# A change to a kernel

A Trainium2 kernel in Tile for eight cores. Each change is traced through the code before it is run; then its result is given, and at the end why.

## The reference

~~~python
import numpy as np
import jax
import jax.numpy as jnp
def _softmax(x, axis=-1):
    return jax.nn.softmax(x, axis=axis)
def _gelu(x):
    return jax.nn.gelu(x, approximate=True)
def _silu(x):
    return jax.nn.silu(x)
def _sigmoid(x):
    return jax.nn.sigmoid(x)
def _layernorm(x, axis=-1, eps=1e-05):
    m = jnp.mean(x, axis=axis, keepdims=True)
    v = jnp.var(x, axis=axis, keepdims=True)
    return (x - m) / jnp.sqrt(v + eps)
def _scatter_add(tgt, idx, src, axis=0):
    return tgt.at[idx].add(src)
def _segment_sum(src, seg, n):
    return jax.ops.segment_sum(src, seg, n)
kernel_name = 'mk_adj_resnorm_d1_adj_r2_d9d0b1'
def setup_float32(seed: int=0):
    np.random.seed(seed)
    _w = jnp.asarray
    def _rec_inputs():
        import jax
        import jax.numpy as jnp
        _gk = jax.random.key(0)
        x = -0.0005207 + 1.001 * jax.random.normal(jax.random.fold_in(_gk, 1), (8192, 128), jnp.float32)
        _a = jax.random.bernoulli(jax.random.fold_in(_gk, 2), 0.000488281, (8192, 8192))
        _a = jnp.logical_or(_a, jnp.swapaxes(_a, -1, -2))
        _a = jnp.logical_or(_a, jnp.eye(8192, dtype=bool))
        _af = _a.astype(jnp.float32)
        adj = _af
        return (x, adj)
    x, adj = _rec_inputs()
    def _L0_gnn_setup():
        import jax, jax.numpy as jnp
        import numpy as np
        NEG_INF = -9000000000000000.0
        NEG_SLOPE = 0.2
        key = jax.random.key(0)
        k1, k2, k3, k4 = jax.random.split(key, 4)
        N, d_in, d_out = (4096, 128, 128)
        x = jax.random.normal(k1, (N, d_in), dtype=jnp.float32)
        adj = jax.random.randint(k2, (N, N), 0, 2).astype(jnp.float32)
        W = jax.random.normal(k3, (d_in, d_out), dtype=jnp.float32) * (1.0 / np.sqrt(d_in))
        a = jax.random.normal(k4, (2 * d_out,), dtype=jnp.float32) * (1.0 / np.sqrt(2 * d_out))
        return {'x': x, 'adj': adj, 'W': W, 'a': a}
    _L0_gnn_all = _L0_gnn_setup()
    _L0_gnn_in = {k: v for k, v in _L0_gnn_all.items() if k in ('W', 'a')}
    del _L0_gnn_all
    return {'x': x, 'adj': adj, 'L0_gnn_W': _L0_gnn_in['W'], 'L0_gnn_a': _L0_gnn_in['a']}
def reference_float32(x, adj, L0_gnn_W, L0_gnn_a):
    import jax
    import jax.numpy as jnp
    def _L0_gnn_ref(x, adj, W, a):
        import jax, jax.numpy as jnp
        import numpy as np
        NEG_INF = -9000000000000000.0
        NEG_SLOPE = 0.2
        d_out = W.shape[1]
        Wh = x @ W
        e_src = Wh @ a[:d_out]
        e_dst = Wh @ a[d_out:]
        e = jax.nn.leaky_relu(e_src[:, None] + e_dst[None, :], NEG_SLOPE)
        N = Wh.shape[0]
        mask = (adj > 0) | jnp.eye(N, dtype=bool)
        e = jnp.where(mask, e, NEG_INF)
        alpha = jax.nn.softmax(e, axis=1)
        h = alpha @ Wh
        return h
    x = _layernorm(x + _L0_gnn_ref(x, adj, L0_gnn_W, L0_gnn_a), axis=-1)
    return x
_drawn_inputs = setup_float32
def setup_float32(seed=0):
    import zlib
    import numpy as np
    out = dict(_drawn_inputs(seed))
    spreads = {}
    factors = {}
    for name, (base, spread) in spreads.items():
        noise = np.random.default_rng([zlib.crc32(name.encode()), seed]).standard_normal(out[name].shape)
        drawn = base * np.exp(spread * noise) if base else spread * noise
        out[name] = jnp.asarray(drawn.astype(out[name].dtype))
    for name, factor in factors.items():
        out[name] = (out[name] * factor).astype(out[name].dtype)
    return out
def setup_inputs():
    return {k: jnp.asarray(v).astype(jnp.bfloat16) for k, v in setup_float32(0).items()}
def reference(**inputs):
    out = reference_float32(**{k: v.astype(jnp.float32) for k, v in inputs.items()})
    return jax.tree.map(lambda v: v.astype(jnp.bfloat16), out)
~~~

## The kernel

This version passes the check below.

~~~python
from concourse import bass, mybir
from concourse.libnrt import PhysicalAddress, get_dma_mask_from_physical, logical_to_physical_core_id
BF = mybir.dt.bfloat16
F32 = mybir.dt.float32
Alu = mybir.AluOpType
Act = mybir.ActivationFunctionType
AX = mybir.AxisListType
ENG = mybir.EngineType
D = 128
R = 1024
RT = R // 128
U = 32
NP = 4
PC = 2
NO = RT // PC
LIM = 40.0
LOGK = -40.0
TCLIP = 100.0
RCLAMP = 2.718281828 ** (0.8 * LIM + 0.5 + LOGK)
def input_shard_spec():
    return {"adj": (("core_a", "core_b", "hbm"), None), "x": (("core_a", "core_b", "hbm"), None)}
def kernel(tc, ins, outs):
    nc = tc.nc
    x, adj, W, a = ins["x"], ins["adj"], ins["L0_gnn_W"], ins["L0_gnn_a"]
    out = outs[0]
    SYNC = mybir.DependencyInfo(mybir.DependencyClass.Sync, mybir.DependencyReason.DATA)
    LAG = 4
    order, nb = [], 0
    for c in range(16):
        order.append((0, c))
        if c not in (4, 7, 10, 13):
            order.append((1, nb))
            nb += 1
    order += [(1, c) for c in range(nb, 16)]
    batches = [[u, u + 1] for u in range(0, 32, 2)]
    POOL_UNITS = {1, 4, 6, 9, 11, 14, 16, 18, 21, 23, 25}
    NBUF = 13
    with (
        tc.sbuf_pool(name="const", bufs=1) as cp,
        tc.sbuf_pool(name="adjp", bufs=NBUF) as ap_,
        tc.sbuf_pool(name="work", bufs=3) as wp,
        tc.psum_pool(name="psum", bufs=1) as pp,
        tc.manual_schedule(),
    ):
        def const(name, shape, dtype=F32):
            return cp.tile(shape, dtype, name=name)
        x_own = const("x_own", [128, RT, D], BF)
        w_sb = const("w_sb", [128, D], BF)
        a_sb = const("a_sb", [128, 2, D], BF)
        ident = const("ident", [128, 128], BF)
        ident_f = const("ident_f", [128, 128])
        zero = const("zero", [128, 512], BF)
        eps = const("eps", [128, 1])
        ones = const("ones", [128, 1], BF)
        logk = const("logk", [128, 1])
        prod = const("prod", [128, 2, D])
        wa = const("wa", [128, 2])
        wa4 = const("wa4", [128, 4], BF)
        wlo = const("wlo", [128, 2])
        wsb = const("wsb", [128, 2, 128], BF)
        wmean = const("wmean", [128, 1])
        wc = const("wc", [128, D], BF)
        xT = [const(f"xT{al}", [128, 2, 64, 4], BF) for al in range(2)]
        xTn = [xT[n // 4][:].rearrange("d h q t -> d (h q t)")[:, n % 4 * 128:n % 4 * 128 + 128] for n in range(RT)]
        xTo = [xT[al][:].rearrange("d h q t -> d t (h q)") for al in range(2)]
        xw_own = [const(f"xw_own{k}", [128, 2, D], BF) for k in range(NP)]
        xw = const("xw", [128, NP, 8, 2, D], BF)
        t_own = const("t_own", [128, RT])
        c_own = const("c_own", [128, RT])
        tcol = const("tcol", [128, 8, RT])
        s_own = const("s_own", [128, RT])
        ts0 = const("ts0", [128, RT, 4])
        rb = const("rb", [128, 2, 2, 256], BF)
        b_col = const("b_col", [128, 8, RT])
        adjd = const("adjd", [128, RT], BF)
        ro = const("ro", [128, RT])
        bo = const("bo", [128, RT])
        nod = const("nod", [128, RT])
        dfix = const("dfix", [128, RT])
        dg = const("dg", [128, RT, 128], BF)
        rec = const("rec", [128, D + 1])
        every = const("every", [128, 8, RT, D], BF)
        y_all = const("y_all", [128, RT, D], BF)
        xc = const("xc", [128, RT, D])
        xs = const("xs", [128, RT])
        xm = const("xm", [128, RT])
        zs = const("zs", [128, RT, 2, 64])
        v = const("v", [128, RT, D])
        vj = const("vj", [128, PC, D], BF)
        ss = const("ss", [128, RT])
        tclip = const("tclip", [128, RT])
        sq = const("sq", [128, 8, RT])
        okp = const("okp", [128, 1])
        okb = const("okb", [128, 1], BF)
        cnt = const("cnt", [1, 1], mybir.dt.int32)
        rstd = const("rstd", [128, RT])
        rs = const("rs", [128, RT])
        nc.sync.dma_start(out=x_own[:].rearrange("p (a t) d -> p a t d", a=2), in_=x[:, :].rearrange("(a p t) d -> p a t d", a=2, t=4))
        nc.scalar.dma_start(out=w_sb[:], in_=W[:, :])
        nc.sync.dma_start(out=a_sb[:], in_=a[:].rearrange("(o k d) -> o k d", o=1, k=2).to_broadcast([128, 2, D]))
        adj_v = adj[:, :].rearrange("(a p t) (r k j) -> p a t k r j", a=2, t=4, r=8, k=NP)
        adj_t = []
        def load_adj(after=None, part=None):
            u = len(adj_t) - (part == 1)
            if part != 1:
                adj_t.append(ap_.tile([128, 4, 2, 256], BF, name="at"))
            at = adj_t[u]
            al, c = order[u]
            k, r = c // 4, c % 4 * 2
            i = slice(0, 2) if part is None else slice(part, part + 1)
            ld = nc.sync.dma_start(out=at[:, :, i], in_=adj_v[:, al, :, k, r:r + 2, :][:, :, i])
            if after is not None:
                tc.add_manual_dep(ld.ins, after.ins.name, SYNC, reason="behind the exchange")
        for _ in range(2):
            load_adj()
        load_adj(part=0)
        pid = nc.sync.partition_id()
        nc.gpsimd.memset(ident[:], 1.0)
        nc.gpsimd.affine_select(out=ident[:], in_=ident[:], pattern=[[-1, 128]], compare_op=Alu.is_equal,
                                fill=0.0, base=0, channel_multiplier=1)
        nc.vector.memset(zero[:], 0.0)
        nc.vector.memset(logk[:], LOGK)
        nc.vector.memset(eps[:], 1e-5)
        nc.vector.memset(ones[:], 1.0)
        nc.vector.tensor_copy(ident_f[:], ident[:])
        zT = [pp.tile([128, 512], F32, name=f"zT{al}") for al in range(2)]
        sc = zT[0][:, 0:RT * 4].rearrange("p (n k) -> p n k", k=4)
        for _ in range(6):
            nc.tensor.matmul(zT[1][:, :], zero[:, 0:128], zero[:], start=True, stop=True)
        nc.vector.tensor_tensor(prod[:], a_sb[:], w_sb[:].rearrange("p (o d) -> p o d", o=1).to_broadcast([128, 2, D]),
                                Alu.mult)
        nc.vector.tensor_reduce(out=wa[:], in_=prod[:], axis=AX.X, op=Alu.add)
        ptx = [pp.tile([128, 2, 8, 128], BF, name="pta", bufs=3) for _ in range(2)]
        for h in range(2):
            for k in range(4):
                nc.tensor.transpose(ptx[h][:, 0, k, :], x_own[:, h * 4 + k, :], ident[:])
        nc.scalar.activation(vj[:, 0, :], w_sb[:], Act.Copy, accum_out=wmean[:])
        nc.vector.tensor_copy(xTo[0], ptx[0][:, 0, 0:4])
        nc.scalar.copy(xTo[1], ptx[1][:, 0, 0:4])
        nc.gpsimd.tensor_copy(wa4[:, 0:2], wa[:])
        nc.gpsimd.tensor_tensor(wlo[:], wa[:], wa4[:, 0:2], Alu.subtract)
        nc.gpsimd.tensor_copy(wa4[:, 2:4], wlo[:])
        nc.scalar.mul(wmean[:], wmean[:], -1.0 / D)
        nc.scalar.activation(wc[:], w_sb[:], Act.Identity, bias=wmean[:])
        for n in range(RT):
            nc.tensor.matmul(sc[:, n, :], xTn[n], wa4[:], start=True, stop=True)
        for k in range(2):
            nc.vector.tensor_scalar(wsb[:, k, :], zero[:, 0:128], wa4[:, 2 * k:2 * k + 1], None, Alu.add)
        nc.vector.tensor_copy(ts0[:], sc)
        t_inst = nc.vector.tensor_tensor(t_own[:], ts0[:, :, 1], ts0[:, :, 3], Alu.add)
        nc.vector.tensor_scalar(tclip[:], t_own[:], TCLIP, -TCLIP, Alu.min, Alu.max)
        nc.scalar.activation(c_own[:], tclip[:], Act.Exp, scale=0.2)
        pw = pp.tile([128, 2, 4, D], F32, name="pta", bufs=3)
        sbc = pp.tile([128, 2, 512], F32, name="pta", bufs=3)
        def pw_of(n):
            return zT[1][:, n * 128:(n + 1) * 128] if n < 2 else pw[:, n // 4, n % 4, :]
        def mm_xw(n):
            nc.tensor.matmul(pw_of(n), xTn[n], wc[:], start=True, stop=True)
        mm_xw(0)
        mm_xw(1)
        for al in range(2):
            for h in range(2):
                for k in range(2):
                    nc.tensor.matmul(sbc[:, al, h * 256:(h + 1) * 256], wsb[:, k, :],
                                     xT[al][:, h].rearrange("d q t -> d t q"),
                                     start=k == 0, stop=k == 1)
        for n in range(2, RT):
            mm_xw(n)
        def evac_xw(k, engine):
            c = c_own[:, 2 * k:2 * k + 2]
            if k == 1:
                pass
            elif engine is nc.vector:
                nc.vector.tensor_copy(xw_own[k][:, :, D - 1], c)
            else:
                nc.scalar.copy(xw_own[k][:, :, D - 1], c)
            for e in range(2):
                n = 2 * k + e
                src, dst = pw_of(n)[:, 0:D - 1], xw_own[k][:, e, 0:D - 1]
                if engine is nc.vector:
                    last = nc.vector.tensor_scalar(dst, src, c[:, e:e + 1], None, Alu.mult)
                else:
                    last = nc.scalar.activation(dst, src, Act.Copy, scale=c[:, e:e + 1])
            return last
        e_inst = evac_xw(0, nc.vector)
        y_every = nc.dram_tensor("y_every", [128, 8, RT * D], BF)
        ccm = tc.collective(replica_groups=[list(range(8))], shared_outs=[tcol[:], xw[:], every[:], y_every[:]], sems=2 + NP + NO)
        cc = ccm.__enter__()
        inc = cc.remote_dma_broadcast_einops(tcol[:], t_own[:], remote_sem=cc.sems[0], repeat="R p f -> S p R f")
        def send_xw(k):
            inc = cc.remote_dma_broadcast_einops(
                xw[:, k].rearrange("p r e d -> p r (e d)"), xw_own[k][:].rearrange("p n d -> p (n d)"),
                remote_sem=cc.sems[1 + k], repeat="R p f -> S p R f")
            cc.wait_inc(cc.sems[1 + k], inc, acquire=[xw[:, k]])
        send_xw(0)
        cc.wait_inc(cc.sems[0], inc, acquire=[tcol[:]])
        for al in range(2):
            rba = rb[:, al].rearrange("p h f -> p (h f)")
            nc.scalar.activation(rba, sbc[:, al, :], Act.Exp, bias=logk[:], scale=-0.8)
            nc.vector.tensor_scalar(rba, rba, RCLAMP, None, Alu.min)
        nc.scalar.activation(b_col[:], tcol[:], Act.Exp, bias=logk[:], scale=0.8)
        for k in range(1, NP):
            evac_xw(k, nc.scalar)
        nc.gpsimd.tensor_copy(rec[:, 0:D - 1], ident_f[:, 0:D - 1])
        nc.gpsimd.tensor_scalar(rec[:, D - 1:D], ident_f[:, D - 1:D], 1.0, None, Alu.subtract)
        nc.gpsimd.tensor_copy(rec[:, D:D + 1], ident_f[:, D - 1:D])
        late = [
            lambda: nc.vector.tensor_tensor(sq[:], tcol[:], tcol[:], Alu.mult),
            lambda: nc.vector.tensor_scalar(sq[:], sq[:], LIM * LIM, None, Alu.is_le),
            lambda: nc.vector.tensor_reduce(out=okp[:], in_=sq[:], axis=AX.XY, op=Alu.min),
            lambda: nc.vector.tensor_copy(okb[:], okp[:]),
        ]
        jobs = [
            lambda: nc.vector.tensor_tensor(s_own[:], ts0[:, :, 0], ts0[:, :, 2], Alu.add),
            lambda: nc.scalar.activation(ro[:], s_own[:], Act.Exp, bias=logk[:], scale=-0.8),
            lambda: nc.scalar.activation(bo[:], t_own[:], Act.Exp, bias=logk[:], scale=0.8),
            lambda: nc.vector.tensor_scalar(ro[:], ro[:], RCLAMP, None, Alu.min),
            lambda: nc.vector.tensor_scalar(nod[:], adjd[:], 0.0, None, Alu.is_le),
            lambda: nc.vector.tensor_tensor(bo[:], bo[:], ro[:], Alu.max),
            lambda: nc.vector.tensor_tensor(dfix[:], bo[:], nod[:], Alu.mult),
        ]
        for n in range(RT):
            jobs.append(lambda n=n: nc.scalar.activation(dg[:, n, :], ident[:], Act.Copy, scale=dfix[:, n:n + 1]))
        for t in range(RT):
            jobs.append(lambda t=t: nc.scalar.activation(xc[:, t, :], x_own[:, t, :], Act.Copy, accum_out=xs[:, t:t + 1]))
        jobs.append(lambda: nc.scalar.mul(xm[:], xs[:], -1.0 / D))
        for t in range(RT):
            jobs.append(lambda t=t: nc.scalar.activation(xc[:, t, :], x_own[:, t, :], Act.Identity, bias=xm[:, t:t + 1]))
        pts, pTs, gts = {}, {}, {}
        def tile_of(c, e):
            return c // 4, c % 4 * 2 + e // 2, e % 2
        def stage_tr(u):
            at = adj_t[u]
            pt = pp.tile([128, 2, 4, 4, 64], BF, name="pta", bufs=3)
            for e in range(4):
                for t in range(4):
                    for h in range(2):
                        q = slice(h * 64, (h + 1) * 64)
                        nc.tensor.transpose(pt[:, h, e, t, :], at[q, t, e // 2, e % 2 * 128:e % 2 * 128 + 128], ident[q, q])
            pts[u] = pt
        def stage_g(u):
            al, c = order[u]
            if al:
                return
            gt = wp.tile([128, 2, 2, 4, 256], BF, name="gt", bufs=7)
            gts[c] = gt
            for e in range(4):
                k, r, e2 = tile_of(c, e)
                n = 2 * k + e2
                nc.vector.tensor_scalar(gt[:, :, :, e, :].rearrange("p a h f -> p (a h) f"),
                                        rb[:].rearrange("p a h f -> p (a h) f"), b_col[:, r, n:n + 1], None, Alu.max)
        def stage_ew(u):
            al, c = order[u]
            pT = wp.tile([128, 2, 4, 256], BF, name="pT", bufs=7)
            g = gts[c][:, al].rearrange("p h e r -> p (h e r)")
            f = lambda ap: ap.rearrange("p h e r -> p (h e r)")
            pin = pts[u][:].rearrange("p h e t q -> p (h e t q)")
            if u in POOL_UNITS:
                av = wp.tile([128, 2048], BF, name="av", bufs=2)
                nc.scalar.activation(av[:], pin, Act.Sign)
                last = nc.gpsimd.tensor_tensor(f(pT[:]), av[:], g, Alu.mult)
            else:
                last = nc.vector.tensor_tensor(f(pT[:]), pin, g, Alu.min)
            pTs[u] = pT
            return last
        done = [0, 0]
        def stage_mm(u):
            al, c = order[u]
            for e in range(4):
                k, r, e2 = tile_of(c, e)
                nc.tensor.matmul(zT[al][:, :], xw[:, k, r, e2, :], pTs[u][:, :, e, :],
                                 start=(not done[al] and e == 0), stop=(done[al] == 15 and e == 3))
            done[al] += 1
            if done[al] == 12:
                for n in range(4 * al, 4 * al + 4):
                    h, q0 = n % 4 // 2, n % 2 * 32
                    z = zT[al][:, h * 256:(h + 1) * 256].rearrange("d (t q) -> d t q", q=64)
                    nc.tensor.matmul(
                        z[:, :, q0:q0 + 32], xw_own[n // 2][:, n % 2, :], dg[:, n, :].rearrange("k (q t) -> k t q", t=4),
                        start=False, stop=False, skip_group_check=True)
        out_v = out[:, :].rearrange("(r a p t) d -> p a r t d", r=8, a=2, t=4)
        def evac_z(al):
            t4 = slice(al * 4, al * 4 + 4)
            zv = zT[al][:, :].rearrange("p (h t q) -> p h t q", h=2, q=64)
            nc.scalar.copy(zs[:, t4, 0, :], zv[:, 0])
            nc.vector.tensor_copy(zs[:, t4, 1, :], zv[:, 1])
        def residual(c):
            ph = pp.tile([128, PC, 512], F32, name="pta", bufs=3)
            for k in range(PC):
                t = c * PC + k
                nc.tensor.matmul(ph[:, k, 0:D + 1], zs[:, t, :, :].rearrange("p h q -> p (h q)"), rec[:], start=True, stop=True)
            if c == 1:
                nc.tensor.matmul(ph[0:1, 0, 256:257], okb[:], ones[:], start=True, stop=True)
                nc.vector.tensor_copy(cnt[:], ph[0:1, 0, 256:257])
            nc.vector.reciprocal(rs[:, c * PC:(c + 1) * PC], ph[:, :, D])
            for k in range(PC):
                t = c * PC + k
                nc.vector.scalar_tensor_tensor(v[:, t, :], ph[:, k, 0:D], rs[:, t:t + 1], xc[:, t, :], Alu.mult, Alu.add)
            for k in range(PC):
                t = c * PC + k
                nc.scalar.activation(vj[:, k, :], v[:, t, :], Act.Square, accum_out=ss[:, t:t + 1])
        def scale(c):
            ts_ = slice(c * PC, (c + 1) * PC)
            nc.scalar.activation(rstd[:, ts_], ss[:, ts_], Act.Sqrt, bias=eps[:], scale=1.0 / D)
            nc.vector.reciprocal(rstd[:, ts_], rstd[:, ts_])
        def finish(c):
            for k in range(PC):
                t = c * PC + k
                nc.vector.tensor_scalar(y_all[:, t, :], v[:, t, :], rstd[:, t:t + 1], None, Alu.mult)
        def to_rank0(cs):
            for arm in tc.SwitchCoreId([ENG.Pool, ENG.SP]):
                rank = arm.logical % 8
                first = arm.logical - rank
                node = arm.node_id_4
                dst = logical_to_physical_core_id(first, node)
                for c in cs:
                    ts_ = slice(c * PC, (c + 1) * PC)
                    al, t0 = c * PC // 4, c * PC % 4
                    sem = cc.sems[1 + NP + c]
                    if rank:
                        pa = PhysicalAddress.from_phys(dst, node_id=node)
                        cc.remote_dma(every[:, rank, ts_, :], y_all[:, ts_, :], remote_sem=sem, pid=pa.pnc, routing_id=pa.rid,
                                      dma_engine_mask=get_dma_mask_from_physical(int(arm) % 128, dst))
                    else:
                        inc = sum(bin(get_dma_mask_from_physical(logical_to_physical_core_id(first + r, node), dst)).count("1")
                                  for r in range(1, 8))
                        cc.wait_inc(sem, inc, acquire=[every[:, 1:8, ts_, :]])
                        nc.sync.dma_start(out=out_v[:, al, 0, t0:t0 + PC, :], in_=y_all[:, ts_, :])
                        nc.sync.dma_start(out=out_v[:, al, 1:8, t0:t0 + PC, :], in_=every[:, 1:8, ts_, :])
        load_adj(after=e_inst, part=1)
        done_units = []
        tail_a = [lambda: evac_z(0), lambda: None, lambda: residual(0), lambda: residual(1),
                  lambda: (scale(0), scale(1), finish(0), finish(1), to_rank0([0, 1]))]
        sched = {}
        for b, us in enumerate(batches):
            for u in us:
                sched.setdefault(b + (1 if u not in POOL_UNITS else 3), []).append(u)
        stage_g(0)
        stage_g(1)
        for b in range(len(batches) + 1):
            us = batches[b] if b < len(batches) else []
            for u in us:
                stage_tr(u)
                if b == 0:
                    for _ in range(4):
                        nc.tensor.matmul(zT[1][:], zero[:, 0:128], zero[:], start=True, stop=True)
            ew = sorted(us, key=lambda u: u not in POOL_UNITS)
            for u in ew:
                if u not in POOL_UNITS:
                    stage_ew(u)
            for u in ew:
                if u in POOL_UNITS:
                    stage_ew(u)
            for u in batches[b + 1] if b + 1 < len(batches) else []:
                stage_g(u)
            if b in (0, 4, 7):
                if b == 0:
                    nc.vector.tensor_copy(xw_own[1][:, :, D - 1], c_own[:, 2:4])
                send_xw({0: 1, 4: 2, 7: 3}[b])
            while len(adj_t) < min(U, [8, 9, 12, 14, 16][b] if b < 5 else U, len(done_units) + 2 + NBUF):
                load_adj()
            if b == 2:
                nc.sync.dma_start(
                    out=adjd[:], in_=adj[:, :].flatten()[bass.ds(pid * R, R, 8 * R + 1)].rearrange("(n p) -> p n", n=RT))
            done_units.extend(us)
            if b == 13:
                nc.scalar.activation(rs[:, 0:1], eps[:], Act.Sqrt)
            if b >= 4:
                for _ in range(min(3, len(jobs))):
                    jobs.pop(0)()
            if 9 <= b < 13:
                late.pop(0)()
            for u in sched.get(b, []):
                stage_mm(u)
                if done[0] == 16 and tail_a:
                    tail_a.pop(0)()
        for job in tail_a:
            job()
        evac_z(1)
        residual(2)
        residual(3)
        scale(2)
        finish(2)
        to_rank0([2])
        scale(3)
        finish(3)
        to_rank0([3])
        safe = nc.values_load(cnt[0:1, 0:1], min_val=0, max_val=128)
        with tc.If(safe < 128):
            def flat(dtype):
                at = ap_.tile([128, 4, 2, 256], BF, name="at")
                return at[:].rearrange("p t r c -> p (t r c)").bitcast(dtype)[:, 0:1024]
            small = const("small", [128, 16])
            mx = const("mx", [128, 8])
            t_row = nc.dram_tensor("t_row", [8 * R], F32)
            nc.sync.dma_start(out=t_row[:].rearrange("(r n p) -> p r n", r=8, p=128), in_=tcol[:])
            def chunk(n, ch):
                at, tr, pen = flat(BF), flat(F32), flat(F32)
                nc.sync.dma_start(out=at, in_=adj[n * 128:(n + 1) * 128, ch * R:(ch + 1) * R])
                nc.sync.dma_start(out=tr, in_=t_row[ch * R:(ch + 1) * R].rearrange("(o c) -> o c", o=1).to_broadcast([128, R]))
                nc.vector.tensor_scalar(pen, at, 0.0, -1e30, Alu.is_le, Alu.mult)
                return tr, pen
            def lrelu(dst, src):
                nc.vector.scalar_tensor_tensor(dst, src, 0.2, src, Alu.mult, Alu.max)
            for n in range(RT):
                s, t = s_own[:, n:n + 1], t_own[:, n:n + 1]
                neg_m, wd, u0, u1 = (small[:, i:i + 1] for i in range(4))
                for ch in range(8):
                    tr, pen = chunk(n, ch)
                    nc.vector.tensor_tensor(pen, pen, tr, Alu.add)
                    nc.vector.tensor_reduce(out=mx[:, ch:ch + 1], in_=pen, axis=AX.X, op=Alu.max)
                nc.vector.tensor_reduce(out=u0, in_=mx[:], axis=AX.X, op=Alu.max)
                nc.vector.tensor_tensor(u0, u0, t, Alu.max)
                nc.vector.tensor_tensor(u0, u0, s, Alu.add)
                lrelu(u1, u0)
                nc.vector.tensor_scalar(neg_m, u1, -1.0, None, Alu.mult)
                zf = pp.tile([128, 512], F32, name="zT0")
                for ch in range(8):
                    tr, pen = chunk(n, ch)
                    z, l, p = flat(F32), flat(F32), flat(BF)
                    nc.vector.tensor_scalar(z, tr, s, None, Alu.add)
                    lrelu(l, z)
                    nc.vector.tensor_scalar(z, tr, TCLIP, -TCLIP, Alu.min, Alu.max)
                    nc.vector.scalar_tensor_tensor(l, z, -0.2, l, Alu.mult, Alu.add)
                    nc.vector.tensor_tensor(l, l, pen, Alu.add)
                    nc.scalar.activation(p, l, Act.Exp, bias=neg_m)
                    pt = pp.tile([128, 2, 8, 128], BF, name="pta", bufs=3)
                    for i in range(RT):
                        nc.tensor.transpose(pt[:, 0, i, :], p[:, i * 128:(i + 1) * 128], ident[:])
                    pTf = flat(BF)
                    nc.vector.tensor_copy(pTf, pt[:, 0].rearrange("p i r -> p (i r)"))
                    for i in range(RT):
                        nc.tensor.matmul(zf[:, 0:D], pTf[:, i * 128:(i + 1) * 128], xw[:, i // 2, ch, i % 2, :],
                                         start=ch == 0 and i == 0, stop=False)
                nc.vector.tensor_tensor(u0, s, t, Alu.add)
                lrelu(u1, u0)
                nc.vector.scalar_tensor_tensor(u1, tclip[:, n:n + 1], -0.2, u1, Alu.mult, Alu.add)
                nc.scalar.activation(wd, u1, Act.Exp, bias=neg_m)
                nc.vector.tensor_tensor(wd, wd, nod[:, n:n + 1], Alu.mult)
                nc.vector.tensor_scalar(dg[:, n, :], ident[:], wd, None, Alu.mult)
                nc.tensor.matmul(zf[:, 0:D], dg[:, n, :], xw_own[n // 2][:, n % 2, :], start=False, stop=True)
                h, xr = flat(F32)[:, 0:D], flat(BF)[:, 0:D]
                nc.sync.dma_start(out=xr, in_=x[n * 128:(n + 1) * 128, :])
                nc.vector.reciprocal(u0, zf[:, D - 1:D])
                nc.vector.tensor_scalar(h[:, 0:D - 1], zf[:, 0:D - 1], u0, None, Alu.mult)
                nc.vector.tensor_reduce(out=u1, in_=h[:, 0:D - 1], axis=AX.X, op=Alu.add)
                nc.vector.tensor_scalar(h[:, D - 1:D], u1, -1.0, None, Alu.mult)
                nc.vector.tensor_tensor(h, h, xr, Alu.add)
                nc.vector.tensor_reduce(out=u0, in_=h, axis=AX.X, op=Alu.add)
                nc.vector.tensor_scalar(u0, u0, -1.0 / D, None, Alu.mult)
                nc.vector.tensor_scalar(h, h, u0, None, Alu.add)
                sqh = flat(F32)[:, 0:D]
                nc.vector.tensor_tensor(sqh, h, h, Alu.mult)
                nc.vector.tensor_reduce(out=u0, in_=sqh, axis=AX.X, op=Alu.add)
                nc.scalar.activation(u1, u0, Act.Sqrt, bias=eps[:], scale=1.0 / D)
                nc.vector.reciprocal(u0, u1)
                nc.vector.tensor_scalar(y_all[:, n, :], h, u0, None, Alu.mult)
            inc = cc.remote_dma_broadcast_einops(
                y_every[:], y_all[:].rearrange("p n d -> p (n d)"), remote_sem=cc.sems[1 + NP + NO], repeat="R p f -> S p R f")
            cc.wait_inc(cc.sems[1 + NP + NO], inc, acquire=[y_every[:]])
            nc.sync.dma_start(out=out[:, :].rearrange("(r n p) d -> p r n d", r=8, p=128),
                              in_=y_every[:].rearrange("p r (n d) -> p r n d", n=RT))
        ccm.__exit__(None, None, None)
~~~

## The check

Each version is built for the chip and then run in the instruction-level simulator with its race detector on. The run must end, and the outputs must be finite and agree with the reference within bounds. A version can fail by a data race, a semaphore race, a deadlock, NaN or inf, wrong values, a read of memory that it has not written, or a refusal by the build. The simulator fills memory that was never written with NaN and refuses most reads of bytes that still belong to an earlier tile. Tile gives a tile its slot at its first write; tiles of one tag take their slots in the order in which the code first writes them, while other ready work may be reordered; a deadlock over slots is found when the kernel is built. The race detector takes semaphore waits and drains, with what follows from them, as order. Queue order serves between TensorE's matmuls and transposes, except in the row-tile case below; on another engine it does not order a compute instruction's write after an earlier compute instruction's read, whatever the distance. It also counts as data races, when nothing orders them, two engines on one PSUM bank and 32-partition quadrant, reads included; two matmuls from different row tiles of one tiling mode into one bank and quadrant; and two Pool instructions in which different Q7 cores both read or both write the same 16 partitions, the cores being counted from each operand's start partition. A wait on an engine's compute instruction covers its earlier compute instructions. Most reads of SBUF or PSUM bytes last written under another tensor's name are refused, padding included.

## Change 1, to the kernel above

~~~diff
--- before.py
+++ after.py
@@ -148,6 +148,7 @@
             nc.vector.tensor_scalar(wsb[:, k, :], zero[:, 0:128], wa4[:, 2 * k:2 * k + 1], None, Alu.add)
         nc.vector.tensor_copy(ts0[:], sc)
         t_inst = nc.vector.tensor_tensor(t_own[:], ts0[:, :, 1], ts0[:, :, 3], Alu.add)
+        t_inst = nc.vector.tensor_scalar(t_own[:], t_own[:], -150, None, Alu.add)
         nc.vector.tensor_scalar(tclip[:], t_own[:], TCLIP, -TCLIP, Alu.min, Alu.max)
         nc.scalar.activation(c_own[:], tclip[:], Act.Exp, scale=0.2)
         pw = pp.tile([128, 2, 4, D], F32, name="pta", bufs=3)
@@ -212,6 +213,7 @@
         ]
         jobs = [
             lambda: nc.vector.tensor_tensor(s_own[:], ts0[:, :, 0], ts0[:, :, 2], Alu.add),
+            lambda: nc.vector.tensor_scalar(s_own[:], s_own[:], 150, None, Alu.add),
             lambda: nc.scalar.activation(ro[:], s_own[:], Act.Exp, bias=logk[:], scale=-0.8),
             lambda: nc.scalar.activation(bo[:], t_own[:], Act.Exp, bias=logk[:], scale=0.8),
             lambda: nc.vector.tensor_scalar(ro[:], ro[:], RCLAMP, None, Alu.min),
~~~

### Trace

1. The diff, hunk by hunk.
 - Hunk 1 adds an in-place VectorE `tensor_scalar` on `t_own` ([128, 8] fp32, SBUF), adding -150 before `tclip`, `c_own` and the broadcast to `tcol`.
 - Hunk 2 adds one entry to `jobs`: an in-place +150 on `s_own`, between its sum and the `ro` activation.
 - No tag, PSUM bank or semaphore changes.

2. Operands and order. Both additions are SBUF fp32 with an immediate, legal on VectorE. The Trainium skill (VectorE) warns that same-engine read-after-write is not safe without a semaphore; Tile tracks the in-place chain and emits it. `t_own` is broadcast later in the code, so `tcol` carries the shifted values on all cores.

3. Does the longer list starve a consumer? It was 7+8+8+1+8 = 32 entries and is now 33. Three are popped per trip from b = 4. The `dg` entries are now 8..15, the last popped at b = 9. `done[0] == 12` comes with u18, a Pool unit of batch 9, at b = 12. Entry 32 is popped at b = 14, ahead of that trip's `stage_mm`; `residual(0)` is the third tail entry, so `xc` is ready. Closed.

4. Main-path values. `tclip` is -100 everywhere, so `c_own` = exp(-20) ≈ 2.06e-9, normal in bf16. `b_col` = exp(0.8·(-150) - 40), near exp(-160), underflows to 0. `rb` comes from `sbc`, not from `s_own`, and stays near exp(-40) = 4e-18. `gt` = max(rb, 0) is positive. The denominator is about 4e-18 · 2e-9 per neighbour, near 1e-26, normal fp32 in zT and in fp32 `zs`. Its reciprocal, near 1e26, is finite. `ro` and `bo` are 0, so `dfix` and `dg` are 0. The main result is finite but wrong, since the weights ignore t.

5. Does the wrong result stand? `sq` = tcol² is near 22500, above `LIM * LIM` = 1600, so `is_le` gives 0, `okp` is 0 on every partition, and `cnt` is 0. `tc.If(safe < 128)` is taken. Every core holds the same t set in `tcol`, so all eight enter and the broadcast inside it has all its partners.

6. Fallback algebra. s + t is unchanged by the shifts. `l` = lrelu(s+t) - 0.2·(-100) + pen, minus the row maximum: at most exp(20) = 4.9e8, finite in bf16. Times `xw`'s factor exp(-20) this is order 1. Masked entries get -1e30 and exp gives 0. Column D-1 of `xw` holds c, so the ratio cancels it up to bf16 rounding below half a percent. The self entry exists in adj, so the denominator is positive. The own term uses `tclip` the same way, and `nod` is 0.

7. Row orders in the fallback. `xTo` writes position p·4+t, so `xTn[n]` is rows n·128+p; `t_own`, `s_own`, `xw_own` and `adjd` all follow that. `t_row` with "(r n p)", `adj[n * 128:...]`, `xw[:, i // 2, ch, i % 2, :]`, `x[n * 128:...]` and the final "(r n p) d" agree. `y_all` is overwritten for all n in this order before the broadcast.

8. Fallback slots and banks. The second pass writes at, tr, pen, z, l, p, pTf: seven of 13 `at` slots. Tail tiles xr, h, sqh follow. Each is written before its read. PSUM: `zf` reuses the zT0 slot; `pt` uses 2048 bytes of a pta slot, another bank. `start` is set only for ch 0, i 0, so no second group clears the accumulator. The per-n dg matmul adds with start False.

9. Fallback semaphores. `sems` = 2+4+4 = 10; index 1+NP+NO = 9 is in range and used once. `acquire=[y_every[:]]` stands before the output DMA. Do the earlier sends of `y_all` end before its overwrite? Tile records the remote DMA and the rank 0 DMA as readers of `y_all`; the rank 0 write of `out` precedes the final write through tracked DMAs. How the builder tracks completion across the switch is not printed.

10. Forecast. The shift cancels algebraically and sends every core down the exact path. The riskiest new access is the fallback's overwrite of `y_all` and `out` after the main send, closed by Tile's dependencies on those same tensors. No certain fault was found, so a pass is expected.

Verdict before the run: it passes the check (chance of passing: 85 in 100).

### Result

The version passed the check.

## Why change 1 passed

A near version produced NaN or inf:

~~~text
concourse.bass_interp.WorkerFailure: Worker process crashed during simulation: 1 (exit code 1), 5 (exit code 1), 6 (exit code 1), 7 (exit code 1), 8 (exit code 1)
Worker 1 raised bass_rust.NonfiniteError: dt.float32@tcol_133_set:[[64, 128], [1, 64]]_acted has 8192 nonfinite elements, 100%
(The other workers' errors are in this exception's `raised`, and on stderr.)
~~~

From that version to this one:

~~~diff
--- before.py
+++ after.py
@@ -149,5 +149,5 @@
         nc.vector.tensor_copy(ts0[:], sc)
         t_inst = nc.vector.tensor_tensor(t_own[:], ts0[:, :, 1], ts0[:, :, 3], Alu.add)
-        t_inst = nc.vector.tensor_scalar(t_own[:], t_own[:], 200, None, Alu.add)
+        t_inst = nc.vector.tensor_scalar(t_own[:], t_own[:], -150, None, Alu.add)
         nc.vector.tensor_scalar(tclip[:], t_own[:], TCLIP, -TCLIP, Alu.min, Alu.max)
         nc.scalar.activation(c_own[:], tclip[:], Act.Exp, scale=0.2)
@@ -214,5 +214,5 @@
         jobs = [
             lambda: nc.vector.tensor_tensor(s_own[:], ts0[:, :, 0], ts0[:, :, 2], Alu.add),
-            lambda: nc.vector.tensor_scalar(s_own[:], s_own[:], -200, None, Alu.add),
+            lambda: nc.vector.tensor_scalar(s_own[:], s_own[:], 150, None, Alu.add),
             lambda: nc.scalar.activation(ro[:], s_own[:], Act.Exp, bias=logk[:], scale=-0.8),
             lambda: nc.scalar.activation(bo[:], t_own[:], Act.Exp, bias=logk[:], scale=0.8),
~~~

The place most easily broken is `nc.scalar.activation(b_col[:], tcol[:], Act.Exp, bias=logk[:], scale=0.8)`. With -150 its exponent is near 0.8·(-150) - 40 = -160, so `b_col` underflows to 0. `stage_g` takes `Alu.max` with `rb`, near exp(-40), so the main path stays finite.

The near version added 200 instead. There the exponent is near 120, past about 88.7 where fp32 exp overflows. Its message names `tcol`, an activation result and 8192 elements, all nonfinite: 128 × 64 is the whole of `b_col`. By that message, this nonfinite activation result stopped the run. Two lines differ, and the one behind this message is `tensor_scalar(t_own[:], t_own[:], 200, None, Alu.add)`. The other, -200 on `s_own`, would give the later `ro` activation an exponent near 120 as well. The sign and size of the constants are what protect this version.

The main path's weights are still wrong, because they ignore t. Squares near 22500 exceed `LIM * LIM` = 1600, so `okp` and `cnt` are 0 and `tc.If(safe < 128)` is taken on every core. The fallback recomputes from `s + t`, where the shifts cancel. `tclip` at -100 gives exp(20) in the weight and exp(-20) in `xw`, including the denominator column. The result overwrites `y_all` and `out`. No chip run of this version is shown.

The trace in hindsight. The forecast was right. Steps 4 to 6 decided it: the exponential underflows harmlessly, the guard fires on all eight cores, and the fallback's shift and clip cancel. The recounted numbers hold: 33 jobs ending at b = 14, the twelfth `done[0]` at u18 in b = 12, ten semaphores with index 9 in range.

Step 9 rested on unprinted builder behaviour, namely how completion is tracked across the switch. The pass settles, for the simulator, the doubt about overwriting `y_all` and `out` after the earlier sends. The trace did not set out the opposite sign of the shift, which is where the near version fails.

To carry over. When a constant shift is added before an exponential, evaluate each exponent that uses the shifted value, scale and bias included, against fp32 overflow. Then check whether a guard sends the run to a path where the shift cancels.
